# A change to a kernel

A Trainium2 kernel in Tile. Each change is traced through the code before it is run; then its result is given, and at the end why.

## The inputs

From the reference program:

~~~python
kernel_name = 'mk_conv_preact_d2_conv_nhwc96_8543c6'
~~~

The reference program's inputs, by name, type and shape:

~~~text
x: float32 [16, 64, 64, 96]
L0_conv_W1: float32 [384, 96]
L0_conv_b1: float32 [384]
L0_conv_W2: float32 [96, 384]
L0_conv_b2: float32 [96]
L0_conv_coef: float32 [384, 3]
L1_conv_in_proj_w: float32 [384, 96]
L1_conv_conv_w: float32 [192, 1, 3, 3]
L1_conv_conv_b: float32 [192]
L1_conv_x_proj_weight: float32 [4, 38, 192]
L1_conv_dt_projs_weight: float32 [4, 192, 6]
L1_conv_dt_projs_bias: float32 [4, 192]
L1_conv_A_logs: float32 [768, 16]
L1_conv_Ds: float32 [768]
L1_conv_out_norm_w: float32 [192]
L1_conv_out_norm_b: float32 [192]
L1_conv_out_proj_w: float32 [96, 192]
~~~

## The kernel

This version passes the check below. Parts that the changes do not touch are left out, as marked.

~~~python
from contextlib import ExitStack
import numpy as np
import concourse.bass as bass
import concourse.tile as tile
from concourse import mybir
from concourse._compat import with_exitstack
F32 = mybir.dt.float32
AF = mybir.ActivationFunctionType
ALU = mybir.AluOpType
AX = mybir.AxisListType
PSUM = bass.MemoryType.PSUM
C = 96
HW = 64
L = HW * HW
UPS = 2 * HW
HB = 3
DI = 2 * C
NS = 16
ND = 4
RANK = 6
T = 1024
NT = L // T
NQ = 4
QT = T // NQ
TB = 512
# ... lines 26 to 42 stand in the diff
        return t
    w1t_s = load(w1t, "w1t_s")
    b1_s = load(b1, "b1_s")
    up_s = load(up, "up_s")
    down_s = load(down, "down_s")
    ident_s = load(ident, "ident_s")
    gmask_s = load(gmask, "gmask_s")
    bumps_s = load(bumps, "bumps_s")
    convb_s = load(convb, "convb_s")
    xpt_s = load(xpt, "xpt_s")
    dtw_s = load(dtw, "dtw_s")
    fold_s = load(fold, "fold_s")
    a_s = load(alog, "a_s")
    pmat_s = load(pmat, "pmat_s")
    zwt_s = const.tile([C, DI], F32, name="zwt_s")
    nc.sync.dma_start(out=zwt_s, in_=inpt[:, DI:2 * DI])
# ... lines 59 to 62 left out
    eps_n = const.tile([128, 1], F32, name="eps_n")
    nc.gpsimd.memset(eps_n, NEPS)
    mean_s = const.tile([128, 1], F32, name="mean_s")
    nc.gpsimd.memset(mean_s, 1.0 / DI)
    w2c_s = const.tile([128, HB, C], F32, name="w2c_s")
    mt_s = const.tile([C, C], F32, name="mt_s")
    cb_s = const.tile([C, 1], F32, name="cb_s")
    wtap_s = const.tile([C, 9, DI], F32, name="wtap_s")
    pd_s = const.tile([128, 2, DI], F32, name="pd_s")
    ow_s = const.tile([128, 2, C], F32, name="ow_s")
    ob_s = const.tile([128, 2, C], F32, name="ob_s")
    with tc.tile_pool(name="setup", bufs=1) as sp, tc.tile_pool(name="setup_ps", bufs=1, space=PSUM) as spp:
# ... lines 75 to 95 left out
        for j in range(HB):
            nc.tensor.matmul(cb_ps, lhsT=w2_r[:, j, :], rhs=cv[:, j:j + 1], start=(j == 0), stop=(j == HB - 1))
        nc.vector.tensor_add(cb_s, cb_ps, b2_r)
        inx = sp.tile([C, DI], F32, name="inx")
        nc.sync.dma_start(out=inx, in_=inpt[:, 0:DI])
        cw = sp.tile([C, 9, DI], F32, name="cw")
# ... lines 102 to 104 left out
        nc.scalar.activation(a_s, a_s, AF.Exp)
        nc.vector.tensor_scalar(a_s, a_s, -1.0, None, ALU.mult)
        dsk_r = sp.tile([128, 2, ND], F32, name="dsk_r")
        nc.sync.dma_start(out=dsk_r, in_=dsk)
        dsum = sp.tile([128, 2], F32, name="dsum")
        nc.vector.tensor_reduce(dsum, dsk_r, AX.X, ALU.add)
        nc.vector.memset(dsum[0:64, 1:2], 1.0)
        on_r = sp.tile([128, 2, 2], F32, name="on_r")
        nc.sync.dma_start(out=on_r[:, :, 0], in_=onw)
        nc.sync.dma_start(out=on_r[:, :, 1], in_=onb)
        op_r = sp.tile([128, 2, C], F32, name="op_r")
        nc.sync.dma_start(out=op_r, in_=opt)
        for i in range(2):
# ... lines 118 to 140 stand in the diff
        s = small.tile([C, 8], F32, name="gs")
        for t in range(8):
            junk = piece([C, TB], "junk")
            nc.scalar.activation(junk, xt[:, TB * t:TB * t + TB], AF.Identity, accum_out=s[:, t:t + 1])
            if t % 2:
                yield
        yield
        m_ps = bank([C, 8], "m_ps")
        nc.tensor.matmul(m_ps, lhsT=gmask_s, rhs=s, start=True, stop=True)
        yield
# ... lines 151 to 157 stand in the diff
            nc.scalar.activation(
                junk, xt[:, TB * t:TB * t + TB], AF.Square, bias=nmean, accum_out=s2[:, t:t + 1]
            )
            if t % 2:
                yield
        yield
        v_ps = bank([C, 8], "v_ps")
        nc.tensor.matmul(v_ps, lhsT=gmask_s, rhs=s2, start=True, stop=True)
# ... lines 166 to 286 stand in the diff
            nc.scalar.activation(
                xgp[:, 8 * t + 1:8 * t + 9, 1:HW + 1],
# ... lines 289 to 297 stand in the diff
                    dy, dx = divmod(tap, 3)
                    nc.tensor.matmul(
# ... lines 300 to 305 stand in the diff
                nc.tensor.matmul(
# ... lines 307 to 358 stand in the diff
                for i, (w, of) in enumerate(((pmat_s[:, 0, oc], y0), (pd_s[:, 0, oc], u0), (pd_s[:, 1, oc], yu))):
# ... lines 360 to 366 stand in the diff
                        rhs=ycol[i].rearrange("c (w h) -> c h w", h=HW)[:, 8 * t:8 * t + 8, :],
                        start=False, stop=(i == 1),
# ... lines 369 to 399 stand in the diff
                nc.scalar.activation(o[:, m, :], o_ps[:, m, :], AF.Identity, scale=r[:, m:m + 1])
            e_ps = bank([128, 4, C], "oe_ps")
            for m in range(4):
                px = slice(128 * m, 128 * m + 128)
# ... lines 404 to 416 stand in the diff
            cp = es.enter_context(tc.tile_pool(name="sc_bc", bufs=5))
            p3 = es.enter_context(tc.tile_pool(name="sc_3", bufs=3))
# ... lines 419 to 441 stand in the diff
                    yield
# ... lines 443 to 456 stand in the diff
                        nc.scalar.activation(e, e, AF.Exp, scale=-1.0)
                        yield
# ... lines 459 to 464 stand in the diff
                        nc.vector.tensor_sub(s, d, s)
                        yield
                        dtu = pj.tile([128, TB], F32, name="dtu")
# ... lines 468 to 475 stand in the diff
                for what in ("dtu", "delta"):
                    t = p3.tile([128, T], F32, name=what)
                    nc.sync.dma_start(
                        out=t, in_=ctx[what][v][32 * (s0 + e):32 * (s0 + e) + 32, :].unsqueeze(1).to_broadcast(
                            [32, NQ, T]
                        )
                    )
                    got.append(t)
                return got
            def fetch_bc(ctx, r, j):
                got = []
                for what in range(2):
                    t = cp.tile([128, T], F32, name="bt" if what == 0 else "ct")
                    first = NS * what + NQ * j
                    nc.sync.dma_start(
                        out=t, in_=ctx["rows"][r, first:first + NQ, :].unsqueeze(0).to_broadcast([32, NQ, T])
                    )
                    got.append(t)
                return got
            ypart = {}
            def fetch_y0(lc, bi):
                y0 = yp.tile([128, 2 * QT], F32, name="y0")
# ... lines 498 to 503 stand in the diff
            bc = {(0, j): fetch_bc(ctxs[0], 0, j) for j in range(NQ)}
            ops = {(0, e): fetch(ctxs[0], 0, e) for e in range(2)}
            y0s, states, ys = {}, [None] * len(blocks), {}
# ... lines 507 to 513 stand in the diff
                da = aps.tile([128, T], F32, name="da")
                nc.scalar.activation(da, ops[n // NQ, e][1], AF.Exp, scale=a_s[:, k, g, units[n][2]:units[n][2] + 1])
                das[n, e] = da
            def drive(n, e):
                b = p3.tile([128, T], F32, name="b")
                nc.gpsimd.tensor_mul(b, ops[n // NQ, e][0], bc[blocks[units[n][1]][2], units[n][2]][0])
# ... lines 520 to 541 stand in the diff
                if j == 0 and pair == 1:
                    nc.tensor.matmul(
                        y.rearrange("p e t -> p (e t)"), lhsT=ident_s, rhs=y0s.pop((lc, bi)), start=True,
                        stop=False, skip_group_check=True,
                    )
                for e in range(2):
                    hc = hcs.pop((n, e))
                    for q in range(NQ):
                        nc.tensor.matmul(
                            y[32 * q:32 * q + 32, e, :], lhsT=fold_s, rhs=hc[:, QT * q:QT * q + QT],
                            start=(pair == 0 and j == 0 and e == 0), stop=(j == NQ - 1), skip_group_check=True,
# ... lines 553 to 562 stand in the diff
                    nc.sync.dma_start(out=part, in_=yt.rearrange("p e t -> p (e t)"))
                else:
                    g = s0 if v < 2 else 4
# ... lines 566 to 639 stand in the diff
                    bc[0, j] = fetch_bc(ctxs[st + 1], 0, j)
# ... lines 641 to 663 stand in the diff
    r[:lo] = 1.0
    r[n - lo + 1:] = 1.0
    r[lo] = r[n - lo] = edge
    k = np.arange(n)
    return (np.cos(2 * np.pi * (np.outer(k, k) % n) / n) @ r) / n
def _constants():
    p, j = np.arange(UPS)[:, None], np.arange(HW)[None, :]
    up = 2.0 * _low_pass(UPS, 1.0)[(p - 2 * j) % UPS]
    down = _low_pass(UPS, 0.5)[(2 * j - p) % UPS]
    c = np.arange(C)
    p128, c32 = np.arange(128), np.arange(32)
    bumps = np.zeros((128, 1))
    bumps[[2 * NS + RANK, 64 + 2 * NS + RANK]] = 1.0
    made = {
        "up": np.concatenate([up.T, up.T]),
        "down": down,
        "fold": p128[:, None] // NQ == c32[None, :],
        "ident": np.eye(128),
        "gmask": (c[:, None] // 3 == c[None, :] // 3) / (3.0 * L),
        "pmat": _blocks(np.eye(DI) - 1.0 / DI),
        "bumps": bumps,
    }
    return {k: np.ascontiguousarray(v, dtype=np.float32) for k, v in made.items()}
def _blocks(a):
    return np.stack([a[0:128], np.concatenate([a[128:], a[128:]])], axis=1)
def _layout(i):
    xpt = np.zeros((128, 2, 3, 128), np.float32)
    dtw = np.zeros((128, 2, 3, 128), np.float32)
    xw = i["L1_conv_x_proj_weight"]
    for k in range(ND):
        p, o = k // 2, 64 * (k % 2)
        rows = np.concatenate([xw[k, RANK:], xw[k, :RANK]]).T
        xpt[:, p, k % 2, o:o + 2 * NS + RANK] = rows[0:128]
        xpt[o:o + 64, p, 2, o:o + 2 * NS + RANK] = rows[128:]
        steps = np.concatenate([i["L1_conv_dt_projs_weight"][k].T, i["L1_conv_dt_projs_bias"][k][None, :]])
        at = slice(o + 2 * NS, o + 2 * NS + RANK + 1)
        dtw[at, p, k % 2, :] = steps[:, 0:128]
        dtw[at, p, 2, o:o + 64] = steps[:, 128:]
    alog = i["L1_conv_A_logs"].reshape(ND, DI // 32, 32, NQ, NQ).transpose(2, 4, 0, 1, 3)
# ... lines 703 to 709 stand in the diff
        "w2t": w2.T.reshape(HB, 128, C).swapaxes(0, 1),
        "b2": i["L0_conv_b2"].reshape(C, 1),
        "coef": i["L0_conv_coef"].reshape(HB, 128, 3).swapaxes(0, 1),
        "inpt": i["L1_conv_in_proj_w"].T,
        "convw": i["L1_conv_conv_w"].reshape(DI, 9).T,
# ... lines 715 to 717 left out
        "alog": alog.reshape(128, ND, DI // 32, NQ),
        "dsk": _blocks(i["L1_conv_Ds"].reshape(ND, DI).T),
        "onw": _blocks(i["L1_conv_out_norm_w"]),
        "onb": _blocks(i["L1_conv_out_norm_b"]),
        "opt": _blocks(i["L1_conv_out_proj_w"].T),
    }
    return {k: np.ascontiguousarray(v) for k, v in laid.items()}
def kernel(**inputs):
# ... lines 726 to 742 stand in the diff
~~~

## The check

Each version is built for the chip and then run in the instruction-level simulator with its race detector on. The run must end, and the outputs must be finite and agree with the reference within bounds. A version can fail by a data race, a semaphore race, a deadlock, NaN or inf, wrong values, a read of memory that it has not written, or a refusal by the build. The simulator fills memory that was never written with NaN and refuses most reads of bytes that still belong to an earlier tile. Tile gives a tile its slot at its first write; tiles of one tag take their slots in the order in which the code first writes them, while other ready work may be reordered; a deadlock over slots is found when the kernel is built.

## Change 1, to the kernel above

~~~diff
--- before.py
+++ after.py
@@ -26,17 +26,20 @@
 GEPS = 1e-5
 NEPS = 1e-5
 BOTH = "natural_log_exp_and_others"
-SLICES = 470
+POS = 3 * 8 * 6 * NQ
+SLICES = 490
+PSLICES = 52
 @with_exitstack
 def tile_two_blocks(
     ctx: ExitStack, tc: tile.TileContext,
     x, w1, w1t, b1, w2t, b2, coef, inpt, convw, convb, xpt, dtw, alog, dsk, onw, onb, opt,
-    up, down, fold, ident, gmask, pmat, bumps, out, xs_d, z_d, x1_d, y_d,
+    up, down, fold, ident, gmask, pmat, bumps, out,
 ):
     nc = tc.nc
-    B = x.shape[0] - 1
+    B = x.shape[0]
     const = ctx.enter_context(tc.tile_pool(name="const", bufs=1))
     dram = ctx.enter_context(tc.tile_pool(name="dram", bufs=2, space=bass.MemoryType.DRAM))
+    dimg = ctx.enter_context(tc.tile_pool(name="dimg", bufs=3, space=bass.MemoryType.DRAM))
     def load(src, name):
         t = const.tile(list(src.shape), F32, name=name)
         nc.sync.dma_start(out=t, in_=src)
@@ -118,23 +121,14 @@
             nc.vector.tensor_scalar(pd_s[:, i, :], pmat_s[:, i, :], dsum[:, i:i + 1], None, ALU.mult)
             nc.vector.tensor_scalar(ow_s[:, i, :], op_r[:, i, :], on_r[:, i, 0:1], None, ALU.mult)
             nc.vector.tensor_scalar(ob_s[:, i, :], op_r[:, i, :], on_r[:, i, 1:2], None, ALU.mult)
-        zero = sp.tile([128, L], F32, name="zero")
-        nc.vector.memset(zero, 0.0)
-        nc.sync.dma_start(out=x1_d[0], in_=zero[0:C, :])
-        for v in range(3):
-            nc.sync.dma_start(out=xs_d[0, v], in_=zero)
-        for h in range(2):
-            nc.sync.dma_start(out=z_d[0, C * h:C * h + C], in_=zero[0:C, :])
-            for r in range(2):
-                nc.sync.dma_start(out=y_d[0, r, C * h:C * h + C], in_=zero[0:C, :])
     b16 = ctx.enter_context(tc.tile_pool(name="b16", bufs=1))
-    b24 = ctx.enter_context(tc.tile_pool(name="b24", bufs=1))
+    b18 = ctx.enter_context(tc.tile_pool(name="b18", bufs=1))
     b12 = ctx.enter_context(tc.tile_pool(name="b12", bufs=1))
-    b2p = ctx.enter_context(tc.tile_pool(name="b2", bufs=9))
+    b2p = ctx.enter_context(tc.tile_pool(name="b2", bufs=11))
     small = ctx.enter_context(tc.tile_pool(name="small", bufs=2))
-    bps = ctx.enter_context(tc.tile_pool(name="b_ps", bufs=2, space=PSUM))
+    banks = []
     def bank(shape, name):
-        return bps.tile(shape, F32, name=name, tag="bank")
+        return banks[-1].tile(shape, F32, name=name, tag="bank")
     def piece(shape, name):
         return b2p.tile(shape, F32, name=name, tag="piece")
     def norm(xt):
@@ -151,7 +145,6 @@
         junk8 = small.tile([C, 8], F32, name="junk8")
         nmean = small.tile([C, 1], F32, name="nmean")
         nc.scalar.activation(junk8, m_ps, AF.Identity, scale=-1.0, accum_out=nmean)
-        yield
         s2 = small.tile([C, 8], F32, name="gs2")
         for t in range(8):
             junk = piece([C, TB], "junk")
@@ -166,121 +159,153 @@
         yield
         var = small.tile([C, 1], F32, name="var")
         nc.scalar.activation(junk8, v_ps, AF.Identity, accum_out=var)
-        yield
         rg = small.tile([C, 1], F32, name="rg")
         nc.scalar.activation(var, var, AF.Ln, bias=eps_g[0:C])
         nc.scalar.activation(rg, var, AF.Exp, scale=-0.5)
         nb = small.tile([C, 1], F32, name="nb")
+        yield
         nc.vector.tensor_mul(nb, nmean, rg)
         yield
         return rg, nb
-    def front(xi, so):
-        x_c = x[xi].rearrange("b h c w -> (b c) h w")
-        x_h = x[xi].rearrange("b h c w -> (b h) c w")
+    def front(mi):
+        x_c = x[mi].rearrange("h c w -> c h w")
+        x_h = x[mi]
+        made = image[mi] = {
+            "xs": dimg.tile([3, 128, L], F32, name="xs_d"),
+            "z": dimg.tile([DI, L], F32, name="z_d"),
+            "x1": dimg.tile([C, L], F32, name="x1_d"),
+        }
         xt = b16.tile([C, L], F32, name="xt", tag="b16")
         nc.sync.dma_start(out=xt.rearrange("c (h w) -> c h w", w=HW), in_=x_c)
         for _ in range(4):
             yield
         rg, nb = yield from norm(xt)
         s_d = dram.tile([UPS, C, HW], F32, name="s_d")
-        for half in range(2):
-            t2 = b24.tile([UPS, HW, C], F32, name="t2", tag="b24")
-            for q in range(2):
-                p0 = 64 * half + 32 * q
-                t1 = b12.tile([HW, 32, C], F32, name="t1", tag="b12")
-                for cg in range(3):
-                    xr = []
-                    for i in range(2):
-                        t = piece([128, 8, HW], "xr")
-                        for a in range(2):
-                            c0 = 48 * a + 16 * cg + 8 * i
-                            nc.sync.dma_start(out=t[64 * a:64 * a + 64], in_=x_h[:, c0:c0 + 8, :])
-                        xr.append(t)
+        def fetch_x(cg):
+            xr = []
+            for i in range(2):
+                t = piece([128, 8, HW], "xr")
+                for a in range(2):
+                    c0 = 48 * a + 16 * cg + 8 * i
+                    nc.sync.dma_start(out=t[64 * a:64 * a + 64], in_=x_h[:, c0:c0 + 8, :])
+                xr.append(t)
+            return xr
+        for p0 in range(0, UPS, 32):
+            t1 = b18.tile([HW, 32, C], F32, name="t1", tag="b18")
+            t2 = b12.tile([UPS, 32, C], F32, name="t2", tag="b12")
+            xr = fetch_x(0)
+            for _ in range(3):
+                yield
+            for cg in range(3):
+                u_ps = [bank([HW, 16, 32], "u_ps") for _ in range(2)]
+                for k in range(16):
+                    for a in range(2):
+                        on = slice(64 * a, 64 * a + 64)
+                        nc.tensor.matmul(
+                            u_ps[a][:, k, :], lhsT=xr[k // 8][on, k % 8, :], rhs=up_s[on, p0:p0 + 32],
+                            start=True, stop=True,
+                        )
+                    if k == 7:
+                        yield
+                if cg < 2:
+                    xr = fetch_x(cg + 1)
+                yield
+                for a in range(2):
+                    c0 = 48 * a + 16 * cg
+                    nc.scalar.copy(t1[:, :, c0:c0 + 16].rearrange("w p c -> w c p"), u_ps[a])
                     yield
+            def widen(g):
+                ps = bank([C, 4, UPS], "xu_ps")
+                for p in range(4):
+                    nc.tensor.matmul(
+                        ps[:, p, :], lhsT=t1[:, 4 * g + p, :], rhs=up_s[0:HW, :], start=True, stop=True
+                    )
+                return ps
+            def normed(ps):
+                xu = piece([C, 4, UPS], "xu")
+                nc.scalar.activation(xu, ps, AF.Identity, scale=rg, bias=nb)
+                return xu
+            xu_ps = widen(0)
+            yield
+            xu = normed(xu_ps)
+            yield
+            o_last = None
+            for g in range(8):
+                h_ps, hsq = [None] * HB, [None] * HB
+                for j in range(HB + 1):
+                    if j:
+                        hsq[j - 1] = piece([128, 4 * UPS], "hsq")
+                        nc.scalar.activation(hsq[j - 1], h_ps[j - 1], AF.Square, bias=b1_s[:, j - 1:j])
+                    elif o_last is not None:
+                        nc.scalar.copy(*o_last)
+                    if j < HB:
+                        h_ps[j] = bank([128, 4 * UPS], "h_ps")
+                        nc.tensor.matmul(
+                            h_ps[j], lhsT=w1t_s[:, 128 * j:128 * (j + 1)],
+                            rhs=xu.rearrange("c p q -> c (p q)"), start=True, stop=True,
+                        )
+                    elif g < 7:
+                        xu_ps = widen(g + 1)
                     yield
-                    u_ps = [bank([HW, 16, 32], "u_ps") for _ in range(2)]
-                    for k in range(16):
-                        for a in range(2):
-                            on = slice(64 * a, 64 * a + 64)
+                o_ps = bank([UPS, 4, C], "o_ps")
+                for p in range(4):
+                    if p == 2:
+                        yield
+                    nc.tensor.matmul(o_ps[:, p, :], lhsT=xu[:, p, :], rhs=mt_s, start=True, stop=False)
+                    for j in range(HB):
+                        nc.tensor.matmul(
+                            o_ps[:, p, :], lhsT=hsq[j][:, UPS * p:UPS * (p + 1)], rhs=w2c_s[:, j, :],
+                            start=False, stop=(j == HB - 1),
+                        )
+                    if p == 1 and g < 7:
+                        xu_next = normed(xu_ps)
+                row = 4 * g
+                o_last = t2[:, row:row + 4, :], o_ps
+                if g < 7:
+                    xu = xu_next
+                yield
+            nc.scalar.copy(*o_last)
+            yield
+            d_ps, sd = {}, {}
+            for cg in range(3 + 2):
+                if cg < 3:
+                    d_ps[cg] = bank([128, 8, HW], "d_ps")
+                    for k in range(8):
+                        for e in range(4):
                             nc.tensor.matmul(
-                                u_ps[a][:, k, :], lhsT=xr[k // 8][on, k % 8, :], rhs=up_s[on, p0:p0 + 32],
+                                d_ps[cg][32 * e:32 * e + 32, k, :], lhsT=t2[:, :, 32 * cg + 8 * e + k], rhs=down_s,
                                 start=True, stop=True,
                             )
-                        if k == 7:
-                            yield
-                    yield
-                    for a in range(2):
-                        c0 = 48 * a + 16 * cg
-                        nc.scalar.copy(t1[:, :, c0:c0 + 16].rearrange("w p c -> w c p"), u_ps[a])
-                        yield
-                o_last = None
-                for g in range(8):
-                    xu_ps = bank([C, 4, UPS], "xu_ps")
-                    for p in range(4):
-                        nc.tensor.matmul(
-                            xu_ps[:, p, :], lhsT=t1[:, 4 * g + p, :], rhs=up_s[0:HW, :], start=True, stop=True
-                        )
-                    yield
-                    xu = piece([C, 4, UPS], "xu")
-                    nc.scalar.activation(xu, xu_ps, AF.Identity, scale=rg, bias=nb)
-                    if o_last is not None:
-                        nc.scalar.copy(*o_last)
-                    hsq = []
-                    for j in range(HB):
-                        h_ps = bank([128, 4 * UPS], "h_ps")
-                        nc.tensor.matmul(
-                            h_ps, lhsT=w1t_s[:, 128 * j:128 * (j + 1)], rhs=xu.rearrange("c p q -> c (p q)"),
-                            start=True, stop=True,
-                        )
-                        yield
-                        hs = piece([128, 4 * UPS], "hsq")
-                        nc.scalar.activation(hs, h_ps, AF.Square, bias=b1_s[:, j:j + 1])
-                        hsq.append(hs)
-                    o_ps = bank([UPS, 4, C], "o_ps")
-                    for p in range(4):
-                        nc.tensor.matmul(o_ps[:, p, :], lhsT=xu[:, p, :], rhs=mt_s, start=True, stop=False)
-                        for j in range(HB):
-                            nc.tensor.matmul(
-                                o_ps[:, p, :], lhsT=hsq[j][:, UPS * p:UPS * (p + 1)], rhs=w2c_s[:, j, :],
-                                start=False, stop=(j == HB - 1),
-                            )
-                        if p == 1:
-                            yield
-                    o_last = (t2[:, 32 * q + 4 * g:32 * q + 4 * g + 4, :], o_ps)
-                yield
-                nc.scalar.copy(*o_last)
-            sd = None
-            for cg in range(12):
-                d_ps = bank([HW, 8, HW], "d_ps")
-                for k in range(8):
-                    nc.tensor.matmul(
-                        d_ps[:, k, :], lhsT=t2[:, :, 8 * cg + k], rhs=down_s, start=True, stop=True
-                    )
-                if sd is not None:
-                    nc.sync.dma_start(out=s_d[64 * half:64 * half + 64, 8 * cg - 8:8 * cg, :], in_=sd)
-                yield
-                sd = piece([HW, 8, HW], "sd")
-                nc.scalar.copy(sd, d_ps)
-            yield
-            nc.sync.dma_start(out=s_d[64 * half:64 * half + 64, 88:96, :], in_=sd)
-        s = b24.tile([UPS, C, HW], F32, name="s", tag="b24")
-        nc.sync.dma_start(out=s, in_=s_d)
-        x1 = b16.tile([C, L], F32, name="x1", tag="b16")
-        nc.sync.dma_start(out=x1.rearrange("c (h w) -> c h w", w=HW), in_=x_c)
-        for _ in range(10):
-            yield
+                if cg - 2 in sd:
+                    for e in range(4):
+                        c0 = 32 * (cg - 2) + 8 * e
+                        nc.sync.dma_start(out=s_d[p0:p0 + 32, c0:c0 + 8, :], in_=sd[cg - 2][32 * e:32 * e + 32])
+                if cg - 1 in d_ps:
+                    sd[cg - 1] = piece([128, 8, HW], "sd")
+                    nc.scalar.copy(sd[cg - 1], d_ps.pop(cg - 1))
+                yield
+        s = [
+            b12.tile([UPS, C, 32], F32, name="s0", tag="b12"), b18.tile([UPS, C, 32], F32, name="s1", tag="b18")
+        ]
+        for i in range(2):
+            nc.sync.dma_start(out=s[i], in_=s_d[:, :, 32 * i:32 * i + 32])
+        for _ in range(8):
+            yield
+        x1 = xt
         x1v = x1.rearrange("c (h w) -> c w h", w=HW)
-        for j0 in range(0, HW, 8):
-            e_ps = bank([C, 8, HW], "e_ps")
-            for j in range(8):
-                nc.tensor.matmul(e_ps[:, j, :], lhsT=s[:, :, j0 + j], rhs=down_s, start=True, stop=True)
-            yield
-            dst = x1v[:, j0:j0 + 8, :]
-            nc.vector.scalar_tensor_tensor(dst, e_ps, cb_s, dst, ALU.add, ALU.add)
-        yield
-        nc.sync.dma_start(out=x1_d[so].rearrange("b c l -> (b c) l"), in_=x1)
+        add = None
+        for j0 in range(0, HW + 8, 8):
+            if add is not None:
+                dst = x1v[:, j0 - 8:j0, :]
+                nc.vector.scalar_tensor_tensor(dst, add, cb_s, dst, ALU.add, ALU.add)
+            if j0 < HW:
+                add = bank([C, 8, HW], "e_ps")
+                for j in range(8):
+                    nc.tensor.matmul(add[:, j, :], lhsT=s[j0 // 32][:, :, (j0 + j) % 32], rhs=down_s, start=True, stop=True)
+            yield
+        nc.sync.dma_start(out=made["x1"], in_=x1)
         rg, nb = yield from norm(x1)
-        xgp = b24.tile([C, HW + 2, HW + 2], F32, name="xgp", tag="b24")
+        xgp = b18.tile([C, HW + 2, HW + 2], F32, name="xgp", tag="b18")
         for edge in (xgp[:, 0, :], xgp[:, HW + 1, :], xgp[:, 1:HW + 1, 0], xgp[:, 1:HW + 1, HW + 1]):
             nc.vector.memset(edge, 0.0)
         for t in range(8):
@@ -289,9 +314,17 @@
                 x1[:, TB * t:TB * t + TB].rearrange("c (h w) -> c h w", w=HW), AF.Identity, scale=rg, bias=nb,
             )
             yield
-        stores = []
         for i, n in ((0, 128), (1, 64)):
             col = b16.tile([n, L], F32, name="col", tag="b16")
+            turned = None
+            def turn(t, row, z):
+                cols = slice(TB * t, TB * t + TB)
+                nc.scalar.copy(
+                    col.rearrange("c (w h) -> c h w", h=HW)[:, 8 * t:8 * t + 8, :],
+                    row.rearrange("c (h w) -> c h w", w=HW),
+                )
+                nc.sync.dma_start(out=made["xs"][2 * i, 0:n, cols], in_=row)
+                nc.sync.dma_start(out=made["z"][128 * i:128 * i + n, cols], in_=z)
             for t in range(8):
                 c_ps = bank([n, 8, HW], "c_ps")
                 for tap in range(9):
@@ -300,6 +333,8 @@
                         c_ps, lhsT=wtap_s[:, tap, 128 * i:128 * i + n],
                         rhs=xgp[:, 8 * t + dy:8 * t + dy + 8, dx:dx + HW], start=(tap == 0), stop=(tap == 8),
                     )
+                    if tap == 2 and turned is not None:
+                        turn(*turned)
                     if tap % 3 == 2 and tap < 8:
                         yield
                 z_ps = bank([n, 8, HW], "z_ps")
@@ -307,52 +342,49 @@
                     z_ps, lhsT=zwt_s[:, 128 * i:128 * i + n], rhs=xgp[:, 8 * t + 1:8 * t + 9, 1:HW + 1],
                     start=True, stop=True,
                 )
-                for to, of in stores:
-                    nc.sync.dma_start(out=to, in_=of)
                 yield
                 row, z = piece([n, TB], "row"), piece([n, TB], "z")
                 nc.scalar.activation(
                     row, c_ps.rearrange("c h w -> c (h w)"), AF.Silu, bias=convb_s[0:n, i:i + 1]
                 )
-                nc.scalar.activation(
-                    col.rearrange("c (w h) -> c w h", h=HW)[:, :, 8 * t:8 * t + 8],
-                    c_ps.rearrange("c h w -> c w h"), AF.Silu, bias=convb_s[0:n, i:i + 1],
-                )
                 nc.scalar.activation(z, z_ps.rearrange("c h w -> c (h w)"), AF.Silu)
                 nc.scalar.preload_act_table_set(BOTH)
-                cols = slice(TB * t, TB * t + TB)
-                stores = [
-                    (xs_d[so, 2 * i, 0:n, cols].rearrange("b c l -> (b c) l"), row),
-                    (z_d[so, 128 * i:128 * i + n, cols].rearrange("b c l -> (b c) l"), z),
-                ]
-            yield
-            for to, of in stores:
-                nc.sync.dma_start(out=to, in_=of)
-            stores = []
-            to = xs_d[so, 1, :, :] if i == 0 else xs_d[so, 2, 64:128, :]
-            nc.sync.dma_start(out=to.rearrange("b c l -> (b c) l"), in_=col)
-    def finish(si, oi):
-        ycol = [b24.tile([128, L], F32, name="ycol0", tag="b24"), b16.tile([64, L], F32, name="ycol1", tag="b16")]
-        nc.sync.dma_start(out=ycol[0], in_=y_d[si, 1, 0:128, :].rearrange("b c l -> (b c) l"))
-        nc.sync.dma_start(out=ycol[1], in_=y_d[si, 1, 128:DI, :].rearrange("b c l -> (b c) l"))
+                turned = t, row, z
+                yield
+            turn(*turned)
+            yield
+            nc.sync.dma_start(out=made["xs"][1] if i == 0 else made["xs"][2, 64:128, :], in_=col)
+    def finish(mi):
+        y_d, xs_d, z_d, x1_d = (image[mi][k] for k in ("y", "xs", "z", "x1"))
+        ycol = [b18.tile([128, L], F32, name="ycol0", tag="b18"), b16.tile([64, L], F32, name="ycol1", tag="b16")]
+        nc.sync.dma_start(out=ycol[0], in_=y_d[1, 0:128, :])
+        nc.sync.dma_start(out=ycol[1], in_=y_d[1, 128:DI, :])
+        def fetch_y(t):
+            cols = slice(TB * t, TB * t + TB)
+            y0, u0, yu = piece([128, TB], "y0"), piece([128, TB], "u0"), piece([128, TB], "yu")
+            nc.sync.dma_start(out=y0, in_=y_d[0, 0:128, cols])
+            nc.sync.dma_start(out=u0, in_=xs_d[0, :, cols])
+            nc.sync.dma_start(out=yu[0:64], in_=y_d[0, 128:DI, cols])
+            nc.sync.dma_start(out=yu[64:128], in_=xs_d[2, 0:64, cols])
+            return y0, u0, yu
+        ahead = fetch_y(0)
         for _ in range(6):
             yield
-        def flat(a):
-            return a.rearrange("b c l -> (b c) l")
+        o_last = None
         for t in range(8):
             cols = slice(TB * t, TB * t + TB)
-            y0, u0, yu = piece([128, TB], "y0"), piece([128, TB], "u0"), piece([128, TB], "yu")
-            nc.sync.dma_start(out=y0, in_=flat(y_d[si, 0, 0:128, cols]))
-            nc.sync.dma_start(out=u0, in_=flat(xs_d[si, 0, :, cols]))
-            nc.sync.dma_start(out=yu[0:64], in_=flat(y_d[si, 0, 128:DI, cols]))
-            nc.sync.dma_start(out=yu[64:128], in_=flat(xs_d[si, 2, 0:64, cols]))
-            yield
-            yield
+            y0, u0, yu = ahead
             z0, z1, xt = piece([128, TB], "z0"), piece([64, TB], "z1"), piece([C, TB], "xt")
-            nc.sync.dma_start(out=z0, in_=flat(z_d[si, 0:128, cols]))
-            nc.sync.dma_start(out=z1, in_=flat(z_d[si, 128:DI, cols]))
-            nc.sync.dma_start(out=xt, in_=flat(x1_d[si, :, cols]))
-            yc = []
+            nc.sync.dma_start(out=z0, in_=z_d[0:128, cols])
+            nc.sync.dma_start(out=z1, in_=z_d[128:DI, cols])
+            nc.sync.dma_start(out=xt, in_=x1_d[:, cols])
+            yc, sq, yz = [], [], []
+            def gate(i):
+                n, z = ((128, z0), (64, z1))[i]
+                sq.append(piece([n, TB], "sq"))
+                yz.append(piece([n, TB], "yz"))
+                nc.scalar.activation(sq[i], yc[i], AF.Square)
+                nc.vector.tensor_mul(yz[i], yc[i], z)
             for ob, n in ((0, 128), (1, 64)):
                 oc = slice(128 * ob, 128 * ob + n)
                 y_ps = bank([n, 8, HW], "yc")
@@ -360,7 +392,14 @@
                     nc.tensor.matmul(
                         y_ps, lhsT=w, rhs=of.rearrange("c (h w) -> c h w", w=HW), start=(i == 0), stop=False
                     )
-                yield
+                if ob == 0 and o_last is not None:
+                    nc.vector.tensor_add(o_last[0], o_last[0], o_last[1])
+                if ob == 1:
+                    gate(0)
+                yield
+                if ob == 0 and o_last is not None:
+                    nc.sync.dma_start(out=o_last[2], in_=o_last[0])
+                    o_last = None
                 for i in range(2):
                     nc.tensor.matmul(
                         y_ps, lhsT=pmat_s[0:128 if i == 0 else 64, i, oc],
@@ -369,31 +408,25 @@
                     )
                 yc.append(y_ps.rearrange("c h w -> c (h w)"))
                 yield
-            sq0, yz0 = piece([128, TB], "sq0"), piece([128, TB], "yz0")
-            nc.scalar.activation(sq0, yc[0], AF.Square)
-            nc.vector.tensor_mul(yz0, yc[0], z0)
-            yield
-            sq1, yz1 = piece([64, TB], "sq1"), piece([64, TB], "yz1")
-            nc.scalar.activation(sq1, yc[1], AF.Square)
-            nc.vector.tensor_mul(yz1, yc[1], z1)
+            gate(1)
+            if t < 7:
+                ahead = fetch_y(t + 1)
+            yield
             v_ps = bank([128, 4], "v_ps")
+            for m in range(4):
+                px = slice(128 * m, 128 * m + 128)
+                nc.tensor.matmul(v_ps[:, m:m + 1], lhsT=sq[0][:, px], rhs=mean_s, start=True, stop=False)
+                nc.tensor.matmul(v_ps[:, m:m + 1], lhsT=sq[1][:, px], rhs=mean_s[0:64], start=False, stop=True)
             o_ps = bank([128, 4, C], "o_ps")
             for m in range(4):
                 px = slice(128 * m, 128 * m + 128)
-                nc.tensor.matmul(v_ps[:, m:m + 1], lhsT=sq0[:, px], rhs=mean_s, start=True, stop=False)
-                nc.tensor.matmul(v_ps[:, m:m + 1], lhsT=sq1[:, px], rhs=mean_s[0:64], start=False, stop=True)
-            for m in range(2):
-                px = slice(128 * m, 128 * m + 128)
-                nc.tensor.matmul(o_ps[:, m, :], lhsT=yz0[:, px], rhs=ow_s[:, 0, :], start=True, stop=False)
-                nc.tensor.matmul(o_ps[:, m, :], lhsT=yz1[:, px], rhs=ow_s[0:64, 1, :], start=False, stop=True)
-            yield
-            r = small.tile([128, 4], F32, name="r")
-            nc.scalar.activation(r, v_ps, AF.Ln, bias=eps_n)
-            nc.scalar.activation(r, r, AF.Exp, scale=-0.5)
-            for m in range(2, 4):
-                px = slice(128 * m, 128 * m + 128)
-                nc.tensor.matmul(o_ps[:, m, :], lhsT=yz0[:, px], rhs=ow_s[:, 0, :], start=True, stop=False)
-                nc.tensor.matmul(o_ps[:, m, :], lhsT=yz1[:, px], rhs=ow_s[0:64, 1, :], start=False, stop=True)
+                nc.tensor.matmul(o_ps[:, m, :], lhsT=yz[0][:, px], rhs=ow_s[:, 0, :], start=True, stop=False)
+                nc.tensor.matmul(o_ps[:, m, :], lhsT=yz[1][:, px], rhs=ow_s[0:64, 1, :], start=False, stop=True)
+                if m == 1:
+                    yield
+                    r = small.tile([128, 4], F32, name="r")
+                    nc.scalar.activation(r, v_ps, AF.Ln, bias=eps_n)
+                    nc.scalar.activation(r, r, AF.Exp, scale=-0.5)
             yield
             o = piece([128, 4, C], "o")
             for m in range(4):
@@ -404,13 +437,18 @@
                 nc.tensor.matmul(e_ps[:, m, :], lhsT=z0[:, px], rhs=ob_s[:, 0, :], start=True, stop=False)
                 nc.tensor.matmul(e_ps[:, m, :], lhsT=z1[:, px], rhs=ob_s[0:64, 1, :], start=False, stop=False)
                 nc.tensor.matmul(e_ps[:, m, :], lhsT=xt[:, px], rhs=ident_s[0:C, 0:C], start=False, stop=True)
-            yield
-            nc.vector.tensor_add(o, o, e_ps)
-            yield
-            nc.sync.dma_start(out=out[oi, cols, :].rearrange("b (m p) c -> (b p) m c", p=128), in_=o)
+                if m == 1:
+                    yield
+            o_last = o, e_ps, out[mi, cols, :].rearrange("(m p) c -> p m c", p=128)
+            yield
+        nc.vector.tensor_add(o_last[0], o_last[0], o_last[1])
+        yield
+        nc.sync.dma_start(out=o_last[2], in_=o_last[0])
     blocks = [(0, 0, 0), (0, 2, 0), (2, 0, 0), (2, 2, 1), (1, 0, 1), (1, 2, 1)]
-    steps = [(0, lc) for lc in range(NT)] + [(1, lc) for lc in range(NT - 1, -1, -1)]
-    def scan(si, background):
+    once = [(0, lc) for lc in range(NT)] + [(1, lc) for lc in range(NT - 1, -1, -1)]
+    steps = [(mi,) + st for mi in range(B) for st in once]
+    image = {}
+    def scan():
         with ExitStack() as es:
             pj = es.enter_context(tc.tile_pool(name="sc_pj", bufs=1))
             up_ = es.enter_context(tc.tile_pool(name="sc_u", bufs=3))
@@ -419,23 +457,23 @@
             p2 = es.enter_context(tc.tile_pool(name="sc_2", bufs=2))
             yp = es.enter_context(tc.tile_pool(name="sc_y", bufs=1))
             stp = es.enter_context(tc.tile_pool(name="sc_st", bufs=2))
+            banks.append(es.enter_context(tc.tile_pool(name="b_ps", bufs=2, space=PSUM)))
             aps = es.enter_context(tc.tile_pool(name="sc_aps", bufs=2, space=PSUM))
             yps = es.enter_context(tc.tile_pool(name="sc_yps", bufs=1, space=PSUM))
             gps = es.enter_context(tc.tile_pool(name="sc_gps", bufs=1, space=PSUM))
-            def project(pair, lc, out):
+            def project(mi, pair, lc, out):
                 out["rows"] = rows = dram.tile([2, 2 * NS, T], F32, name="rows")
                 out["delta"] = [dram.tile([128, T], F32, name=f"delta_d{v}") for v in range(3)]
                 out["dtu"] = [dram.tile([128, T], F32, name=f"dtu_d{v}") for v in range(3)]
+                xs_d = image[mi]["xs"]
                 for t in range(0, T, TB):
                     u = []
                     for v in range(3):
                         uv = up_.tile([128, TB], F32, name="u")
-                        nc.sync.dma_start(
-                            out=uv, in_=xs_d[si, v, :, lc * T + t:lc * T + t + TB].rearrange("b c l -> (b c) l")
-                        )
+                        nc.sync.dma_start(out=uv, in_=xs_d[v, :, lc * T + t:lc * T + t + TB])
                         u.append(uv)
-                    yield
-                    yield
+                    for _ in range(3):
+                        yield
                     pp = gps.tile([128, TB], F32, name="pp", tag="g")
                     for v in range(3):
                         nc.tensor.matmul(pp, lhsT=xpt_s[:, pair, v, :], rhs=u[v], start=(v == 0), stop=(v == 2))
@@ -443,14 +481,15 @@
                     pr = pj.tile([128, TB], F32, name="pr")
                     nc.scalar.activation(pr, pp, AF.Identity, bias=bumps_s)
                     for i, v in enumerate((0, 2, 1)):
+                        yield
                         s = gps.tile([128, TB], F32, name="s", tag="g")
                         nc.tensor.matmul(s, lhsT=dtw_s[:, pair, v, :], rhs=pr, start=True, stop=True)
-                        yield
                         if i == 0:
                             for r in range(2):
                                 nc.sync.dma_start(
                                     out=rows[r, :, t:t + TB], in_=pr[64 * r:64 * r + 2 * NS, :]
                                 )
+                        yield
                         e = pj.tile([128, TB], F32, name="e")
                         d = pj.tile([128, TB], F32, name="d")
                         nc.scalar.activation(e, s, AF.Abs)
@@ -459,6 +498,7 @@
                         nc.scalar.activation(d, e, AF.Ln, bias=one_s)
                         yield
                         nc.vector.scalar_tensor_tensor(d, s, 0.0, d, ALU.max, ALU.add)
+                        yield
                         nc.scalar.activation(s, e, AF.Identity, bias=one_s)
                         yield
                         nc.vector.scalar_tensor_tensor(s, s, -1.0, e, ALU.add, ALU.subtract)
@@ -468,8 +508,10 @@
                         delta = pj.tile([128, TB], F32, name="delta")
                         nc.vector.tensor_mul(dtu, s, u[v])
                         nc.scalar.copy(delta, s)
+                        if i < 2:
+                            yield
+                        nc.sync.dma_start(out=out["dtu"][v][:, t:t + TB], in_=dtu)
                         nc.sync.dma_start(out=out["delta"][v][:, t:t + TB], in_=delta)
-                        nc.sync.dma_start(out=out["dtu"][v][:, t:t + TB], in_=dtu)
             def fetch(ctx, bi, e):
                 v, s0, r = blocks[bi]
                 got = []
@@ -498,6 +540,8 @@
                 nc.sync.dma_start(out=y0, in_=ypart[lc, bi])
                 return y0
             units = [(si_, bi, j) for si_ in range(len(steps)) for bi in range(len(blocks)) for j in range(NQ)]
+            per_step = len(blocks) * NQ
+            per_image = len(once) * per_step
             ctxs = [{} for _ in steps]
             for _ in project(*steps[0], ctxs[0]):
                 pass
@@ -507,7 +551,7 @@
             def group(n, e):
                 st, bi, _ = units[n]
                 v, s0, r = blocks[bi]
-                return 2 * steps[st][0] + r, s0 + e if v < 2 else 4 + e
+                return 2 * steps[st][1] + r, s0 + e if v < 2 else 4 + e
             das, bs, hcs = {}, {}, {}
             def decay(n, e):
                 k, g = group(n, e)
@@ -520,22 +564,21 @@
                 bs[n, e] = b
             def recur(n, e, out):
                 st, bi, j = units[n]
-                pair, lc = steps[st]
-                first = st % NT == 0
+                pair = steps[st][1]
                 da, b = das.pop((n, e)), bs.pop((n, e))
-                before = 0.0 if first else states[bi][0][:, e, j:j + 1]
+                before = 0.0 if st % NT == 0 else states[bi][0][:, e, j:j + 1]
                 if pair == 0:
                     nc.vector.tensor_tensor_scan(out, da, b, before, ALU.mult, ALU.add)
                 else:
                     nc.vector.tensor_tensor_scan(out[:, ::-1], da[:, ::-1], b[:, ::-1], before, ALU.mult, ALU.add)
-            def keep(n, e, h):
+            def keep(n, e, h, copy):
                 st, bi, j = units[n]
                 if st % NT < NT - 1:
-                    end = h[:, T - 1:T] if steps[st][0] == 0 else h[:, 0:1]
-                    nc.scalar.copy(states[bi][1][:, e, j:j + 1], end)
+                    end = h[:, T - 1:T] if steps[st][1] == 0 else h[:, 0:1]
+                    copy(states[bi][1][:, e, j:j + 1], end)
             def read_out(n):
                 st, bi, j = units[n]
-                pair, lc = steps[st]
+                _, pair, lc = steps[st]
                 if j == 0:
                     ys[n // NQ] = yps.tile([128, 2, QT], F32, name="y")
                 y = ys[n // NQ]
@@ -553,10 +596,11 @@
                         )
             def store(n):
                 st, bi, _ = units[n]
-                pair, lc = steps[st]
+                mi, pair, lc = steps[st]
                 v, s0, r = blocks[bi]
                 yt = yp.tile([128, 2, QT], F32, name="yt")
                 nc.scalar.copy(yt, ys.pop(n // NQ))
+                yield
                 if pair == 0:
                     part = dram.tile([128, 2 * QT], F32, name="part", tag=f"part{lc}_{bi}")
                     ypart[lc, bi] = part
@@ -566,74 +610,96 @@
                     for q in range(NQ):
                         first = T * lc + QT * q
                         nc.sync.dma_start(
-                            out=y_d[si, r, 32 * g:32 * g + 64, first:first + QT].rearrange(
-                                "b (e c) t -> (b c) e t", e=2
+                            out=image[mi]["y"][r, 32 * g:32 * g + 64, first:first + QT].rearrange(
+                                "(e c) t -> c e t", e=2
                             ),
                             in_=yt[32 * q:32 * q + 32, :, :],
                         )
+            class Background:
+                def __init__(self, gen, slices, positions):
+                    self.gen, self.slices, self.positions, self.at, self.n = gen, slices, positions, 0, 0
+                def slot(self):
+                    self.at += 1
+                    if self.gen is not None and self.n * self.positions < self.at * self.slices:
+                        self.n += 1
+                        if next(self.gen, 0) == 0:
+                            self.gen = None
+                def drain(self):
+                    while self.gen is not None:
+                        self.n += 1
+                        if next(self.gen, 0) == 0:
+                            self.gen = None
+            nothing = Background(None, 0, 1)
+            ahead_gen = behind_gen = step_gen = nothing
+            def slot():
+                step_gen.slot()
+                (ahead_gen if ahead_gen.gen is not None else behind_gen).slot()
             for e in range(2):
                 drive(0, e)
                 decay(0, e)
-            gen, bg_n = None, 0
             last = len(units) - 1
-            def slot(k):
-                nonlocal gen, bg_n
-                if gen is not None and next(gen, 0) == 0:
-                    gen = None
-                while bg_n < SLICES * (2 * k + 1) // (2 * len(units) - 8):
-                    bg_n += 1
-                    if next(background, 0) == 0:
-                        break
+            storing = None
             for n, (st, bi, j) in enumerate(units):
-                pair, lc = steps[st]
+                mi, pair, lc = steps[st]
                 v, s0, r = blocks[bi]
                 m = n // NQ
+                if n % per_image == 0:
+                    image[mi]["y"] = dram.tile([2, DI, L], F32, name="y_d")
+                    behind_gen.drain()
+                    ahead_gen = behind_gen = nothing
+                    if mi + 1 < B:
+                        ahead_gen = Background(front(mi + 1), SLICES, POS)
+                elif n % per_image == 2 and mi > 0:
+                    behind_gen = Background(finish(mi - 1), SLICES, POS)
                 if j == 0:
                     if bi == 0 and st + 1 < len(steps):
-                        gen = project(*steps[st + 1], ctxs[st + 1])
+                        if steps[st + 1][0] > mi:
+                            ahead_gen.drain()
+                        step_gen = Background(project(*steps[st + 1], ctxs[st + 1]), PSLICES, 60)
                     new = stp.tile([128, 2, NQ], F32, name="new", tag=f"st{bi}")
                     states[bi] = (states[bi][1] if states[bi] else None, new)
                 if j == 1:
+                    ahead = None
                     if bi + 1 < len(blocks):
                         ahead = ctxs[st], bi + 1
                     elif n + NQ <= last:
-                        if gen is not None:
-                            for _ in gen:
-                                pass
-                            gen = None
+                        step_gen.drain()
                         ahead = ctxs[st + 1], 0
-                    else:
-                        ahead = None
                     if ahead:
                         ops[m + 1, 0] = fetch(*ahead, 0)
-                    if n + NQ <= last and steps[units[n + NQ - 1][0]][0] == 1:
+                    if n + NQ <= last and steps[units[n + NQ - 1][0]][1] == 1:
                         st2, bi2, _ = units[n + NQ - 1]
-                        y0s[steps[st2][1], bi2] = fetch_y0(steps[st2][1], bi2)
+                        y0s[steps[st2][2], bi2] = fetch_y0(steps[st2][2], bi2)
                 if n < last:
                     drive(n + 1, 0)
                 h = das[n, 0]
                 recur(n, 0, h)
                 if n < last:
                     drive(n + 1, 1)
-                keep(n, 0, h)
                 hc = p2.tile([128, T], F32, name="hc")
                 nc.vector.tensor_mul(hc, h, bc[r, j][1])
                 hcs[n, 0] = hc
+                keep(n, 0, h, nc.scalar.copy)
                 if n < last:
                     decay(n + 1, 0)
                 if n:
                     read_out(n - 1)
-                slot(2 * n)
-                if n and units[n - 1][2] == NQ - 1:
-                    store(n - 1)
+                slot()
                 h = p2.tile([128, T], F32, name="h")
                 recur(n, 1, h)
-                keep(n, 1, h)
+                keep(n, 1, h, nc.vector.tensor_copy)
                 if n < last:
                     decay(n + 1, 1)
+                if n and units[n - 1][2] == NQ - 1:
+                    storing = store(n - 1)
+                    next(storing)
+                slot()
                 nc.gpsimd.tensor_mul(h, h, bc[r, j][1])
                 hcs[n, 1] = h
-                slot(2 * n + 1)
+                slot()
+                if storing is not None:
+                    next(storing, 0)
+                    storing = None
                 if bi == 2:
                     bc[1, j] = fetch_bc(ctxs[st], 1, j)
                 elif bi == len(blocks) - 1 and st + 1 < len(steps):
@@ -641,23 +707,22 @@
                 if j == 2 and ahead:
                     ops[m + 1, 1] = fetch(*ahead, 1)
             read_out(last)
-            store(last)
-            for _ in background:
+            for _ in store(last):
                 pass
-    def both(*gens):
-        for g in gens:
-            yield from g
-    def at(i):
-        return bass.ds(i, 1)
+            behind_gen.drain()
+            banks.pop()
     with tc.manual_schedule():
-        for _ in front(at(0), at(1)):
-            pass
-    with tc.For_i(0, B, 1) as i:
-        with tc.manual_schedule():
-            scan(at(i + 1), both(finish(at(i), at(i)), front(at(i + 1), at(i + 2))))
-    with tc.manual_schedule():
-        for _ in finish(at(B), at(B)):
-            pass
+        with tc.tile_pool(name="first_ps", bufs=8, space=PSUM) as pool:
+            banks.append(pool)
+            for _ in front(0):
+                pass
+            banks.pop()
+        scan()
+        with tc.tile_pool(name="last_ps", bufs=8, space=PSUM) as pool:
+            banks.append(pool)
+            for _ in finish(B - 1):
+                pass
+            banks.pop()
 def _low_pass(n, edge):
     r = np.zeros(n)
     lo = n // 4
@@ -703,7 +768,7 @@
     w1, w2 = i["L0_conv_W1"], i["L0_conv_W2"]
     x = i["x"].transpose(0, 1, 3, 2)
     laid = {
-        "x": np.concatenate([x, x[0:1]]),
+        "x": x,
         "w1": w1.reshape(HB, 128, C).swapaxes(0, 1),
         "w1t": w1.T,
         "b1": i["L0_conv_b1"].reshape(HB, 128).T,
@@ -726,17 +791,15 @@
     import concourse.bacc as bacc
     from concourse.bass_utils import run_bass_kernel_spmd
     arrays = {**_layout({k: np.asarray(v) for k, v in inputs.items()}), **_constants()}
-    B = arrays["x"].shape[0] - 1
+    B = arrays["x"].shape[0]
     nc = bacc.Bacc("TRN2", target_bir_lowering=False, num_devices=1)
     args = {
         k: nc.dram_tensor(f"in_{k}", a.shape, mybir.dt.from_np(a.dtype), kind="ExternalInput").ap()
         for k, a in arrays.items()
     }
-    args["out"] = nc.dram_tensor("out_0", (B + 1, L, C), F32, kind="ExternalOutput").ap()
-    for name, shape in (("xs_d", (3, 128, L)), ("z_d", (DI, L)), ("x1_d", (C, L)), ("y_d", (2, DI, L))):
-        args[name] = nc.dram_tensor(name, (B + 2,) + shape, F32, kind="Internal").ap()
+    args["out"] = nc.dram_tensor("out_0", (B, L, C), F32, kind="ExternalOutput").ap()
     with tile.TileContext(nc) as tc:
         tile_two_blocks(tc, **args)
     r = run_bass_kernel_spmd(nc, [{f"in_{k}": a for k, a in arrays.items()}], core_ids=[0])
     y = r.results[0]["out_0"]
-    return np.ascontiguousarray(y[1:].reshape(B, HW, HW, C))
+    return np.ascontiguousarray(y.reshape(B, HW, HW, C))
~~~

### Trace

1. Hunks in order.
   - Constants: POS=3*8*6*4=576, SLICES=490, PSLICES=52. B is now the image count. New pool `dimg` (DRAM, bufs=3). The zero-fills of DRAM go.
   - Pools: b24 becomes b18, b2 goes from 9 to 11 slots, and the bank pool comes from a `banks` list.
   - `norm`: yields move.
   - `front`: 32-row passes, t1 in b18, t2 in b12, d_ps over four 32-partition outputs, s split over b12 and b18, x1 = xt, `col` turned from `row` by ACT.
   - `finish`: `fetch_y`, `gate` and `o_last` run one trip late.
   - `scan`: steps over all images, Background objects, three slots per unit, store split by a yield, keep placed later and with a chosen engine.
   - Driver: the For_i is gone, with two 8-bank pools around `scan`. Host: no padding image.

2. Space. b18 holds max(t1 32*96*4=12288, s1 12288, xgp 66*66*4=17424, ycol0 16384)=17424 against 24576 before. b2 grows by 2*2048=4096. The net is about 3 KiB less. PSUM in scan: b_ps 2 + da [128,1024] fp32 2*2 + y 1 + g 1 = 8 banks. `first_ps` and `last_ps` have 8 and stand alone, since `setup_ps` is closed first. Fits.

3. Front banks with 2 slots. Per g the order is h0,h1,h2,xu_ps,o_ps.
   - h1 needs the old o_ps slot: `nc.scalar.copy(*o_last)` is issued at j=0, before it.
   - h2 needs h0, squared at j=1. xu_ps needs h1, squared at j=2. o_ps needs h2, squared at j=3.
   - The next h0 needs xu_ps: `xu_next = normed(xu_ps)` is at p=1.
   - g=7 has no xu_ps, so o_ps takes h1's slot, already squared.
   - d_ps[0] takes h2's, d_ps[1] takes the copied o_ps's, and d_ps[2] takes d_ps[0]'s, copied at cg=1.
   No holder waits on a later reader.

4. Are d_ps outputs legal and complete? lhsT is `t2[:, :, 32*cg+8*e+k]`, 128x32, and the output is at partitions 32e..32e+31. The Trainium skill's TensorE page lets outputs start at 0/32/64/96. Each matmul is a start/stop group alone, so clearing bits in a quadrant loses no data. The stores write `s_d[p0:p0+32, c0:c0+8]` with c0=32*cg+8*e: cg=0..2 and e=0..3 cover 96 channels, and p0=0,32,64,96 covers 128 rows. sd[0] is stored at cg=2, sd[2] at cg=4. Then s0 reads columns 0..31 and s1 32..63, and `(j0+j)%32` indexes them properly.

5. Does x1 = xt still hold x? `norm` only reads xt, with its outputs in junk. The old code reloaded the same `x_c`. The adds read bank `add` before the next e_ps is written, and j0=64 adds columns 56..63. Same value.

6. Turned columns. `turn` writes col as h-rows 8t..8t+7 under "(w h)->c h w" from row's "(h w)", the transpose the removed Silu wrote. It stores xs[0,0:128] or xs[2,0:64]; col goes to xs[1] or xs[2,64:128]. All three planes are written. The final `turn(*turned)` handles t=7 before col's store. Each loop trip calls `turn` only within itself, so i, n and col are current.

7. Pieces in finish with 11 slots. A trip writes z0,z1,xt,sq0,yz0,sq1,yz1,y0',u0',yu',o = 11, as many as there are slots. y0',u0',yu' are fetched after both of the old y0/u0/yu matmul loops. z0(t+1) comes after e_ps's readers of z0(t), and o(t+1) after the store of o(t) in ob=0. Peak live is 10.
   Banks: yc0,yc1,v,o,e. v takes yc0's slot after gate(0), and o takes yc1's after gate(1). e takes v's after the Ln into r. The next yc0 takes o's after the four scaled copies. The next yc1 takes e's after `tensor_add(o_last...)` in ob=0. Closed.

8. Generators. Front yields about 4+13+4*71+8+9+13+8+66=405, finish about 79. At 490/576 per slot front ends near slot 476, before the last step (slot 504), where `ahead_gen.drain()` stands anyway. Finish then ends near slot 569 and is drained at the next image. Front and finish never interleave, so b16, b18 and banks have one user at a time.

9. DRAM tiles. During image mi the xs/z/x1 of mi-1, mi and mi+1 are live: three. Front(mi+2) starts after finish(mi-1) is drained. As for y_d, image mi's is first written in pair 1, after finish(mi-2) was drained; mi-1's is read meanwhile. Could finish(mi-1) start before its last y store? The last store is issued in the new image's unit 0; the Background is made at unit 2. No.

10. Does bc for the next step read `rows` before project writes them? bc[0,0] is fetched at the end of unit 20, after 63 slots. The generator has then had ceil(63*52/60)=55 calls. Project has 2*(3+1+8+8+7)=54 yields, so it is done or at its end; rows for t=512 are written about call 33. Drain at bi=5, j=1 precedes fetch of dtu and delta.

11. Unit order. `h=das[n,0]` is scanned, multiplied, kept, and only then does decay(n+1,0) need its slot. keep(n,1) on DVE precedes the in-place GpSimd multiply; Tile orders both. hc has 2 slots: hc(n+2) follows read_out(n). For y with 1 slot, `next(storing)` issues the ACT copy in unit 4m+4 and the next y write is in 4m+5. Could the yt DMA come after a new yt? It is issued at the end of the same unit. fetch_y0 at j=1 makes SP wait for PE's read_out(n-1), whose inputs were all issued earlier, so no cycle.
   States: `st % NT == 0` restarts at each direction, and 8 steps per image keep that aligned. The unwritten `new` of the last step is never read.

12. Tuple indices: `steps[st][1]` is pair and `[2]` is lc in group, recur, keep, y0s and store. `_, pair, lc` in read_out matches. part{lc}_{bi} is written in pair 0 and fetched for pair 1 of the same image. The last image has no ahead; `finish(B-1)` runs after store(last) and pops its own pool. out has B images, and the host reshapes B.

13. Weighing. No fault appeared. The riskiest new accesses are finish's and scan's reads of the DRAM images, closed by making finish's Background at unit 2 and by `ahead_gen.drain()` before project. The hidden lines leave a small residue. Forecast: the version should run clean.

Verdict before the run: it passes the check (chance of passing: 85 in 100).

### Result

The version passed the check.

## Why change 1 passed

A near version produced NaN or inf:

~~~text
NonfiniteError: y_d_141648 has 65536 nan elements, 12.5%
~~~

From that version to this one:

~~~diff
--- before.py
+++ after.py
@@ -650,6 +650,6 @@
                     if mi + 1 < B:
                         ahead_gen = Background(front(mi + 1), SLICES, POS)
-                    if mi > 0:
-                        behind_gen = Background(finish(mi - 1), SLICES, POS)
+                elif n % per_image == 2 and mi > 0:
+                    behind_gen = Background(finish(mi - 1), SLICES, POS)
                 if j == 0:
                     if bi == 0 and st + 1 < len(steps):
~~~

The easiest place to break was the first read of an image's `y_d`. The last store of an image comes one unit late. For block `(1, 2, 1)` at lc=0 it fills `y_d[1, 64:128, 0:1024]`. The copy into `yt` follows the first `slot()` of the next image's unit 0, and the DMA is issued by `next(storing, 0)` at that unit's end.

In the near version `behind_gen` was made in unit 0. During the last image there is no `front` ahead of it, so the first `slot()` ran `finish(mi - 1)` up to its first yield. That issued the read `y_d[1, 0:128, :]` before the store was written in the code. Tile orders accesses as the code writes them, so nothing made this read wait.

The message fits exactly. The read has 128*4096 = 524288 elements, the missing block 64*1024 = 65536, which is 12.5%. The simulator's NaN fill of unwritten memory shows it.

Here `elif n % per_image == 2 and mi > 0:` creates the generator two units later, after the store. In earlier images `front(mi + 1)` takes the slots first, which hides the fault. The deciding rule, that a read must follow its write in program order, comes from the code's order and the check's description.

On a chip. No chip run of this version is shown, and a pass in the simulator leaves that open.

The trace in hindsight. The forecast was right. Step 9 decided it: it asked whether `finish` could start before the last y store and closed the question with unit 0 against unit 2, the very line the near version lacks.

Step 8 miscounts. "4+13+4*71+8+9+13+8+66=405" is false: `norm` yields 4+1+1+4+1+1+1+1 = 14 times, so `front` yields 407. "near slot 476" is then about 478, and "near slot 569" about 571. Both stay below 504 and 576, so the closure stands.

Step 1 also misdescribes `finish`: only the `o_last` add and store run one trip late. `fetch_y(t + 1)` runs one trip ahead, and `gate(0)` and `gate(1)` run within their own trip, as step 7 uses them.

The result settles the doubt about hidden lines that step 13 kept open, for the simulator only.

To carry over. When a background reader is interleaved with a pipeline whose stores are issued a unit late, check that the reader's first step comes after the last store in program order, especially in the last image, where no other generator delays it.
